# A change to a kernel

A Trainium2 kernel in raw Bass. Each change is traced through the code before it is run; then its result is given, and at the end why.

## The inputs

From the reference program:

~~~python
kernel_name = 'mk_cond_seq_d4_seqx_r2_28f49e'
~~~

The reference program's inputs, by name, type and shape:

~~~text
x: float32 [8, 512, 512]
cond_2048: float32 [8, 1024]
cond_1024: float32 [8, 512]
mask_BxS_ik0: int32 [8, 512]
mask_BxSx1_fk1: float32 [8, 512, 1]
mask_BxS_ff1: float32 [8, 512]
L0_cond_norm_scale: float32 [512]
L0_cond_norm_bias: float32 [512]
L0_cond_Wq: float32 [512, 512]
L0_cond_bq: float32 [512]
L0_cond_Wk: float32 [512, 512]
L0_cond_bk: float32 [512]
L0_cond_Wv: float32 [512, 512]
L0_cond_bv: float32 [512]
L0_cond_film_emb_W: float32 [1024, 1024]
L0_cond_film_emb_b: float32 [1024]
L0_cond_film_norm_scale: float32 [512]
L0_cond_film_norm_bias: float32 [512]
L0_cond_film_out_W: float32 [512, 512]
L0_cond_film_out_b: float32 [512]
L1_cond_ln_w: float32 [512]
L1_cond_ln_b: float32 [512]
L1_cond_Wq: float32 [512, 512]
L1_cond_bq: float32 [512]
L1_cond_Wk: float32 [512, 512]
L1_cond_bk: float32 [512]
L1_cond_Wv: float32 [512, 512]
L1_cond_bv: float32 [512]
L1_cond_W_emb: float32 [1024, 1024]
L1_cond_b_emb: float32 [1024]
L1_cond_ln2_w: float32 [512]
L1_cond_ln2_b: float32 [512]
L1_cond_W_out: float32 [512, 512]
L1_cond_b_out: float32 [512]
L2_cond_norm_w: float32 [512]
L2_cond_norm_b: float32 [512]
L2_cond_q_w: float32 [512, 512]
L2_cond_q_b: float32 [512]
L2_cond_k_w: float32 [512, 512]
L2_cond_k_b: float32 [512]
L2_cond_v_w: float32 [512, 512]
L2_cond_v_b: float32 [512]
L2_cond_emb_w: float32 [1024, 1024]
L2_cond_emb_b: float32 [1024]
L2_cond_sb_norm_w: float32 [512]
L2_cond_sb_norm_b: float32 [512]
L2_cond_out_w: float32 [512, 512]
L2_cond_out_b: float32 [512]
L3_cond_norm1_g: float32 [512]
L3_cond_norm1_b: float32 [512]
L3_cond_norm2_g: float32 [512]
L3_cond_norm2_b: float32 [512]
L3_cond_Wx: float32 [1024, 512]
L3_cond_bx: float32 [1024]
L3_cond_Wz: float32 [1024, 512]
L3_cond_bz: float32 [1024]
L3_cond_Wf: float32 [512, 1024]
L3_cond_bf: float32 [512]
L3_cond_Wada: float32 [1536, 1024]
L3_cond_bada: float32 [1536]
L3_cond_Wc1: float32 [1024, 1024]
L3_cond_bc1: float32 [1024]
L3_cond_Wc2: float32 [1024, 1024]
L3_cond_bc2: float32 [1024]
L3_cond_Wdbc1: float32 [96, 1024]
L3_cond_Wdt1: float32 [1024, 64]
L3_cond_bdt1: float32 [1024]
L3_cond_Alog1: float32 [1024, 16]
L3_cond_Dp1: float32 [1024]
L3_cond_Wdbc2: float32 [96, 1024]
L3_cond_Wdt2: float32 [1024, 64]
L3_cond_bdt2: float32 [1024]
L3_cond_Alog2: float32 [1024, 16]
L3_cond_Dp2: float32 [1024]
~~~

## The kernel

This version passes the check below. Parts that the changes do not touch are left out, as marked.

~~~python
import concourse.bass as bass
from concourse import mybir
from contextlib import ExitStack
F32 = mybir.dt.float32
I32 = mybir.dt.int32
ALU = mybir.AluOpType
ACT = mybir.ActivationFunctionType
AX = mybir.AxisListType
P = 128
B = 8
T = 512
D = 512
E = 1024
N = 16
R = 64
TT = T // P
DT = D // P
ET = E // P
# ... lines 19 to 21 left out
NW, NB, BQ, BK, FS, FH, N2W, N2B = range(8)
G2, B2, BX, BC, BZ, BDT, DPC = 0, 4, 8, 16, 32, 40, 56
class Stages:
    def __init__(self, plan):
        self.plan, self.first, self.by, self.per = plan, {}, [], {}
# ... lines 27 to 32 left out
    def full(self, b, name, k=0):
        return (b + 1) * self.n + self.first[name] + k + 1
    def drained(self, b, name, k=0):
        at = self.first[name] + k
        engine = self.by[at]
        return engine, (b + 1) * self.per[engine] + self.by[: at + 1].count(engine)
    def before(self, b, name, k, ring):
        at = self.first[name] + k - ring
# ... lines 41 to 45 left out
def absent(stages, eng, semaphore, by, b, first, n=1):
    plan = stages.plan
    at = [i[0] for i in plan].index(first)
# ... lines 49 to 51 left out
    before = (b + 1) * count(plan) + count(plan[:at])
    if not isinstance(before, int) or before > 0:
        eng.wait_ge(semaphore, before)
    eng.sem_inc(semaphore, count(plan[at:at + n]))
# ... lines 56 to 65 left out
def prologue(nc, sems, d, mod_all, banks):
    with ExitStack() as ctx:
        sb = lambda n, s, t=F32: ctx.enter_context(nc.sbuf_tensor("pro_" + n, s, t))
        sem = lambda n: sems.take("pro_" + n)
        cond = sb("cond", [B, E])
        ident = sb("ident", [P, P])
        silu_t = sb("silu_t", [P, ET, B])
        w_mod = [sb(f"w_mod{i}", [P, ET, 512]) for i in range(2)]
        cols = sb("cols", [P, 3, 8 * DT])
        raw = sb("raw", [P, 2 * DT, B])
# ... lines 76 to 88 stand in the diff
            @block.sync
            def _(sp):
                sp.dma_start(cond[:, :], d["cond"]).then_inc(loaded, 16)
                sp.dma_start(ident[:, :], d["ident"]).then_inc(loaded, 16)
                sp.dma_start(cols[:, :, :], d["att_cols"]).then_inc(loaded, 16)
                sp.dma_start(ada_bias[:, :, :].rearrange("b r n -> b (r n)"),
                             d["ada_rows"].broadcast_to([B, 5 * D])).then_inc(loaded, 16)
                sp.dma_start(wz[:, :, :], d["wz"].rearrange("(k p) n -> p k n", p=P)).then_inc(loaded, 16)
                for i, (w, c0) in enumerate(pieces):
                    if i >= 2:
# ... lines 99 to 115 stand in the diff
                for i in range(2):
                    sp.wait_ge(stored[i], 128)
            @block.scalar
            def _(act):
                act.wait_ge(loaded, 80)
                act.activation(cond[:, :], cond[:, :], ACT.Silu).then_inc(silu_ready, 1)
            @block.tensor
            def _(pe):
                pe.wait_ge(silu_ready, 1)
                for k in range(ET):
                    last = pe.transpose(banks[0][:, k * B:(k + 1) * B], cond[:, k * P:(k + 1) * P], ident[0:B, 0:B])
                last.then_inc(silu_t_full, 1)
                pe.wait_ge(silu_t_ready, 1)
                for i in range(9):
# ... lines 130 to 163 stand in the diff
                def step(ins):
                    ins.then_inc(mod_step, 1)
                    steps[0] += 1
                    dve.wait_ge(mod_step, steps[0])
                dve.wait_ge(silu_t_full, 1)
                dve.tensor_copy(silu_t[:, :, :].rearrange("p k b -> p (k b)"), banks[0][:, 0:ET * B]
# ... lines 170 to 193 stand in the diff
                step(dve.tensor_tensor(ada_bias[:, 1, :], ada_bias[:, 1, :], ada[:, 0, :], ALU.add))
                step(dve.tensor_tensor(ada[:, 0, :], ada[:, 1, :], ada_bias[:, 0, :], ALU.mult))
                step(dve.tensor_copy(ada[:, 1, :], ada_bias[:, 1, :]))
                dve.sem_inc(ada_ready, 1)
# ... lines 198 to 208 stand in the diff
    dh = D // H
    linear = layer < 2
    if linear:
# ... lines 212 to 217 left out
    def bank_of(name, k):
        if linear:
            return banks[(st.first[name] + k) % 8]
        return banks[(4 if name in ("V", "YT", "K", "Q") else 0) + k]
    pre = f"l{layer}_"
# ... lines 223 to 225 left out
    with ExitStack() as ctx:
        sb = lambda n, s, t=F32: ctx.enter_context(nc.sbuf_tensor(pre + n, s, t))
        sem = lambda n: sems.take(pre + n)
        w = [sb(f"w{i}", [P, DT, D]) for i in range(4)]
        cols = sb("cols", [P, 8 * DT])
        rows = sb("rows", [P, 3, D])
        ident = sb("ident", [P, P])
        block_mask = sb("block_mask", [P, P])
        minus_half = sb("minus_half", [P, TT])
        keep_in = sb("keep_in", [P, B * TT], I32 if layer == 0 else F32)
# ... lines 236 to 240 left out
        xn = sb("xn", [P, TT, D])
        xn_t = sb("xn_t", [P, DT, T])
        k_t = sb("k_t", [P, DT, T])
        v_tm = sb("v_tm", [P, TT, D])
# ... lines 245 to 255 left out
        if linear:
            k_tm, q_tm, y = (sb(n, [P, TT, D]) for n in ("k_tm", "q_tm", "y"))
            h_t = sb("h_t", [P, DT, T])
            attn = sb("attn", [P, DT, P])
        else:
            prob = sb("prob", [P, 2 * HG, T])
            prob_t = sb("prob_t", [P, 2, HG, TT, T])
# ... lines 263 to 270 stand in the diff
        psum_full = sem("psum_full")
        drained = {"act": sem("act_drained"), "dve": sem("dve_drained")}
        mask_ready, stats_ready, mv_ready = sem("mask_ready"), sem("stats_ready"), sem("mv_ready")
# ... lines 274 to 290 left out
        def batches(eng, body):
            with eng.Fori(0, B // 2 - 1) as pair:
# ... lines 293 to 373 left out
        def attention_dve(dve, b):
            def scores(g):
                for i in range(HG):
# ... lines 377 to 380 left out
                    dve.sem_inc(passed, 1)
# ... lines 382 to 384 left out
            def y_copy(quad):
                dve.wait_ge(pv_done, b * NG + quad + 1)
                dve.tensor_copy(y_t[:, quad, :], banks[6 + quad % 2][:, :]).then_inc(y_drained, 1)
            scores(0)
            for g in range(TT * NG):
                if g + 1 < TT * NG:
                    scores(g + 1)
                for i in range(HG):
# ... lines 393 to 396 left out
                    dve.tensor_copy(prob_t[:, (g // TT) % 2, i, :, (g % TT) * P:(g % TT + 1) * P],
                                    banks[4 + u % 2][:, :].rearrange("p (m n) -> p m n", m=TT)).then_inc(pt_ready, 1)
# ... lines 399 to 404 left out
            for t in range(TT):
                dve.wait_ge(psum_full, st.full(b, "YT", t))
                dve.tensor_tensor(y[:, t, :].rearrange("p (h e) -> p h e", e=dh),
                                  bank_of("YT", t)[:, :].rearrange("p (h e) -> p h e", e=dh),
                                  q_sum[:, t, :].unsqueeze(2).broadcast_to([P, H, dh]), ALU.mult
                                  ).then_inc(drained["dve"], 1)
            dve.wait_ge(*wait_drained(b, "YT", TT - 1))
        with nc.Block() as block:
            @block.sync
# ... lines 414 to 432 stand in the diff
                        sp.wait_ge(xb_ready, b + 1)
                        sp.sem_inc(passed, 1)
                        sp.wait_ge(mask_ready, b + 2)
                        sp.sem_inc(passed, 1)
                        load(b + 2, j)
                    sp.wait_ge(out_ready, (b + 1) * TT)
                    sp.sem_inc(passed, 1)
                    sp.dma_start(x_out[b].rearrange("(t p) n -> p t n", p=P), out[j][:, :, :]
                                 ).then_inc(x_stored[j], 16)
                with sp.Fori(0, B // 2 - 1) as pair:
                    for j in range(2):
                        body(pair * 2 + j, pair, j, True)
                for j in range(2):
                    body(B - 2 + j, B // 2 - 1, j, False)
                for j in range(2):
                    sp.wait_ge(x_stored[j], B // 2 * 16 + 16)
            @block.gpsimd
# ... lines 450 to 456 stand in the diff
                    pool.tensor_scalar(rstd[:, :], mv[:, :, 1], EPS, 0.0, ALU.add, ALU.add).then_inc(var_ready, 1)
                    pool.wait_ge(var_ready, b + 1)
                    pool.tensor_tensor(rstd[:, :], rstd[:, :], minus_half[:, :], ALU.pow).then_inc(rstd_ready, 1)
                    pool.wait_ge(x_stored[j], pair * 16 + 16)
                    pool.sem_inc(passed, 1)
                    pool.wait_ge(xn_ready, (b + 1) * TT)
                    pool.tensor_tensor(out[j][:, :, :], x[j][:, :, :],
                                       rows[:, 2, :].unsqueeze(1).broadcast_to([P, TT, D]), ALU.add
                                       ).then_inc(xb_ready, 1)
                def body(b, pair, j, last):
# ... lines 467 to 469 left out
                    pool.sem_inc(passed, 1)
                    pool.tensor_scalar(y_rstd[:, :], y_mv[:, :, 1], EPS, 0.0, ALU.add, ALU.add).then_inc(y_var_ready, 1)
                    pool.wait_ge(y_var_ready, b + 1)
                    pool.tensor_tensor(y_rstd[:, :], y_rstd[:, :], minus_half[:, :], ALU.pow).then_inc(y_rstd_ready, 1)
                norms(0, 0, 0)
# ... lines 475 to 481 stand in the diff
                    act.activation(out, bank_of(name, k)[:, :], func, **kw).then_inc(drained["act"], 1)
                def next_norms(b):
                    for k in range(DT):
                        drain(b, "T", k, xn_t[:, k, :], ACT.Identity, scale=col(NW, k), bias=col(NB, k))
                def next_k(b):
                    for k in range(DT):
                        drain(b, "K", k, k_t[:, k, :], ACT.Identity, bias=col(BK, k))
                def next_q(b):
                    for k in range(DT):
                        drain(b, "Q", k, q_t[:, k, :], ACT.Identity, bias=col(BQ, k))
                def next_exps(b):
                    act.wait_ge(k_max_ready, 2 * (b + 2))
                    for k in range(DT):
                        act.activation(k_t[:, k, :], k_t[:, k, :], ACT.Exp, bias=k_max[:, k:k + 1],
                                       accum_out=k_sum[:, k:k + 1]).then_inc(k_exp_ready, 1)
                    for t in range(TT):
                        act.wait_ge(q_sub_ready, (b + 1) * TT + t + 1)
                        act.activation(q_tm[:, t, :], q_tm[:, t, :], ACT.Exp).then_inc(q_exp_ready, 1)
                def body(b, pair, j, last):
# ... lines 501 to 513 left out
                    for k in range(DT):
                        drain(b, "TY", k, h_t[:, k, :], ACT.Silu,
                              scale=mod_all["gain"][:, layer, k, bass.ds(b, 1)],
                              bias=mod_all["shift"][:, layer, k, bass.ds(b, 1)])
# ... lines 518 to 530 left out
                    next_exps(-1)
                else:
                    next_q(-1)
# ... lines 534 to 545 stand in the diff
                        project(pe, b, "Q", xn_t, wq)
                    else:
                        project_t(pe, b, "Q", wq)
                def body(b, pair, j, last):
                    project(pe, b, "V", xn_t, wv)
                    if linear:
                        pe.wait_ge(k_norm_ready if layer == 0 else k_exp_ready, (b + 1) * DT)
# ... lines 553 to 557 left out
                        for g in range(DT):
                            wait_bank(pe, b, "A", g)
                            for t in range(TT):
                                k_part, v_part = (i[:, t, g * P:(g + 1) * P] for i in (k_tm, v_tm))
                                lhs_t, rhs = (v_part, k_part) if layer == 0 else (k_part, v_part)
# ... lines 563 to 586 left out
                    pe.wait_ge(*wait_drained(b, "TY", DT - 1))
                    project(pe, b, "O", h_t, wo)
                first = [i[0] for i in plan].index("T")
# ... lines 590 to 602 stand in the diff
                    dve.tensor_copy(keep[:, :], keep_in[:, :]).then_inc(const_ready, 1)
                dve.wait_ge(const_ready, 1)
                col = lambda v, k: cols[:, v * DT + k:v * DT + k + 1]
                def norm_stats(b, src, out, agg, stats_sem, agg_sem):
                    for t in range(TT):
                        dve.bn_stats(out[:, t, :], src[:, t, :]).then_inc(stats_sem, 1)
                    for t in range(TT):
                        dve.wait_ge(stats_sem, b * TT + t + 1)
                        dve.sem_inc(passed, 1)
                        dve.bn_aggr(agg[:, t, :], out[:, t, :]).then_inc(agg_sem, 1)
                def mask(b, pair, j):
                    dve.wait_ge(mask_loaded[j], pair * 16 + 16)
                    if layer == 0:
# ... lines 616 to 620 left out
                def norms(b, pair, j):
                    if linear:
                        mask(b, pair, j)
# ... lines 624 to 626 left out
                    if not isinstance(b, int) or b > 0:
                        dve.wait_ge(psum_full, st.full(b - 2, "T", DT - 1))
# ... lines 629 to 631 left out
                def next_k(b):
                    dve.wait_ge(mask_ready, b + 3)
                    for k in range(DT):
                        dve.wait_ge(psum_full, st.full(b, "K", k))
                        dve.scalar_tensor_tensor(k_t[:, k, :], bank_of("K", k)[:, :], col(BK, k), mask_add[:, :],
                                                 ALU.add, ALU.add).then_inc(drained["dve"], 1)
# ... lines 638 to 642 left out
                def next_q(b):
                    for t in range(TT):
                        dve.wait_ge(psum_full, st.full(b, "Q", t))
# ... lines 646 to 653 left out
                def body(b, pair, j, last):
# ... lines 655 to 673 left out
                    if linear:
# ... lines 675 to 681 left out
                        for g in range(DT):
                            dve.wait_ge(psum_full, st.full(b, "A", g))
                            if layer == 0:
                                ins = dve.tensor_tensor(attn[:, g, :], bank_of("A", g)[:, 0:P], block_mask[:, :],
                                                        ALU.mult)
                            else:
                                ins = dve.scalar_tensor_tensor(attn[:, g, :], bank_of("A", g)[:, 0:P],
# ... lines 689 to 713 left out
                    for t in range(TT):
                        dve.wait_ge(psum_full, st.full(b, "O", t))
# ... lines 716 to 727 left out
def ssm_layer(nc, sems, d, mod_all, banks, x_in, x_out):
# ... lines 729 to 739 left out
    GE = 4
# ... lines 741 to 744 left out
    SCANNED = 2 + GE
    BUILT = {"Z1": 0, "MX": 1, "Z0": 2}
    with ExitStack() as ctx:
        sb = lambda n, s, t=F32: ctx.enter_context(nc.sbuf_tensor("ssm_" + n, s, t))
        sem = lambda n: sems.take("ssm_" + n)
        ident = sb("ident", [P, P])
        w_ring = [sb(f"w_ring{i}", [P, DT, P]) for i in range(2)]
        w_out = sb("w_out", [P, ET, D])
        w_dbc = sb("w_dbc", [P, 2, ET, R + 2 * N])
        w_dt = sb("w_dt", [R, 2, E])
        neg_a = sb("neg_a", [P, 2, ET, N])
        bf_row = sb("bf_row", [P, D])
        ada = sb("ada", [P, 3, D])
        gate = sb("gate", [P, D])
# ... lines 759 to 761 left out
        state = [work[:, 2 + i] for i in range(2)]
        skip, xs, xn = work[:, 0], work[:, 1], work[:, 2]
        x = sb("x", [P, TT, D])
        xn_t = sb("xn_t", [P, DT, T])
# ... lines 766 to 771 stand in the diff
        b_rows = sb("b_rows", [P, 2, CH, T])
        dbc_t = sb("dbc_t", [R + 2 * N, T])
        dbc_tm = sb("dbc_tm", [P, TT, R + 2 * N])
# ... lines 775 to 780 left out
        cols = mod_all["ssm_cols"]
        bzc = mod_all["bzc"]
        w_loaded, const_ready, passed = sem("w_loaded"), sem("const_ready"), sem("passed")
# ... lines 784 to 787 left out
        full = sem("full")
        drained = {"act": sem("act_drained"), "dve": sem("dve_drained")}
# ... lines 790 to 796 left out
        da_ready, dbu_ready, scanned, turned, added = sem("da_ready"), sem("dbu_ready"), sem("scanned"), sem("turned"), sem("added")
        silu_ready, gated, out_ready = sem("silu_ready"), sem("gated"), sem("out_ready")
# ... lines 799 to 816 left out
        with nc.Block() as block:
            @block.sync
            def _(sp):
                sp.dma_start(ident[:, :], d["ident"]).then_inc(w_loaded, 16)
                sp.dma_start(w_dbc[:, :, :, :], d["wdbcT"].rearrange("s (k p) n -> p s k n", p=P)).then_inc(w_loaded, 16)
                sp.dma_start(w_dt[:, :, :], d["wdtT"].rearrange("s r n -> r s n")).then_inc(w_loaded, 16)
                sp.dma_start(neg_a[:, :, :, :].rearrange("p s k n -> p (s k n)"), d["alog"]).then_inc(w_loaded, 16)
                sp.dma_start(bf_row[:, :], d["bf_row"].broadcast_to([P, D])).then_inc(w_loaded, 16)
                def load_x(b):
                    sp.dma_start(x[:, :, :], x_in[b].rearrange("(t p) n -> p t n", p=P)).then_inc(x_loaded, 16)
                    sp.dma_start(ada[:, :, :].rearrange("p r n -> p (r n)"),
                                 d["ada_d"][bass.ds(b, 1), :].broadcast_to([P, 3 * D])).then_inc(ada_loaded, 16)
                def store_resid(b):
                    sp.wait_ge(resid_ready, (b + 1) * 3)
                    sp.sem_inc(passed, 1)
                    sp.dma_start(d["resid_d"][b].rearrange("(t p) n -> p t n", p=P), x[:, :, :]
                                 ).then_inc(resid_stored, 16)
                def store_b(b, s, count):
                    sp.wait_ge(*wait_drained(b, f"DBC{s}", 0))
                    sp.sem_inc(passed, 1)
# ... lines 837 to 889 left out
            def _(pool):
# ... lines 891 to 900 left out
                def norms(b):
                    rsqrt(b, mv, rstd, mv_ready, var_ready, rstd_ready)
                    rsqrt(b, mv2, rstd2, mv2_ready, var2_ready, rstd2_ready)
                    rows = lambda row: row.unsqueeze(1).broadcast_to([P, TT, D])
# ... lines 905 to 928 left out
                def body(b, first, last):
                    pool.wait_ge(resid_ready, (b + 1) * 3)
                    pool.wait_ge(full, st.full(b - 1, "T", DT - 1))
                    direction(b, 0)
                    if not last:
# ... lines 934 to 936 left out
                        pool.wait_ge(full, st.full(b, "T", DT - 1))
# ... lines 938 to 942 left out
            def _(act):
                act.wait_ge(w_loaded, 5 * 16)
                flat = neg_a[:, :, :, :].rearrange("p s k n -> p (s k n)")
                act.activation(flat, flat, ACT.Exp).then_inc(const_ready, 1)
                act.wait_ge(const_ready, 1)
                act.activation(flat, flat, ACT.Copy, scale=-1.0).then_inc(const_ready, 1)
                act.wait_ge(const_ready, 2)
                def drain(b, name, k, out, func, bank=None, **kw):
                    act.wait_ge(full, st.full(b, name, k))
# ... lines 952 to 958 left out
                def drain_tile(b, name, m, j, following):
# ... lines 960 to 966 left out
                    else:
                        drain(b, name, m, out, ACT.Identity, bank=j, bias=bias)
# ... lines 969 to 972 left out
                def norms(b):
                    for k in range(DT):
                        drain(b, "T", k, xn_t[:, k, :], ACT.Identity, scale=cols[:, G2 + k:G2 + k + 1],
                              bias=cols[:, B2 + k:B2 + k + 1])
                def softplus(index, direct=False):
                    for m in range(ET):
                        i = index * ET + m
                        act.wait_ge(soft_in, i + 1)
                        act.activation(soft[:, m % 2, :], soft[:, m % 2, :], ACT.Exp).then_inc(soft_out, 1)
                        act.wait_ge(soft_out, 2 * i + 1)
                        act.activation(soft[:, m % 2, :], soft[:, m % 2, :], ACT.Ln, bias=1.0).then_inc(soft_out, 1)
                        if direct:
                            act.activation(y_sum[:, m, :], z[0][:, m, :], ACT.Copy,
                                           scale=cols[:, DPC + m:DPC + m + 1]).then_inc(u_used[0], 1)
                def unit(b, s, g, name, following=None):
                    def part(i):
                        for j in range(2):
                            for r in range(2):
                                n = i * 4 + (2 * j + r)
# ... lines 992 to 999 stand in the diff
                    act.wait_ge(delta_ready, (b * 2 + s + 1) * ET)
                    if name == "Z1":
# ... lines 1002 to 1010 left out
                def deltas(b, sums):
                    sums()
                    if not isinstance(b, int) or b >= 0:
# ... lines 1014 to 1021 left out
                def body(b, first, last):
                    act.wait_ge(dbu_ready, SPARE + b * STEPS)
                    unit(b, 0, 0, "Z1", "MX")
                    act.wait_ge(full, st.full(b, "Y00", 0))
                    unit(b, 0, 1, "MX", None if last else "Z0")
                    act.wait_ge(*wait_drained(b, "MX", ET - 1))
                    for m in range(ET):
                        act.activation(mx[:, m, :], mx[:, m, :], ACT.Silu).then_inc(silu_ready, 1)
# ... lines 1030 to 1045 left out
            def _(pe):
                pe.sem_inc(turned, 1)
                pe.wait_ge(w_loaded, 5 * 16)
# ... lines 1049 to 1051 left out
                def products(b, name, k, pairs, rows_out=P):
# ... lines 1053 to 1056 left out
                    last.then_inc(full, 1)
                def norms(b):
                    pe.wait_ge(xn2_ready, (b + 2) * TT)
                    for k in range(DT):
# ... lines 1061 to 1063 left out
                        last.then_inc(full, 1)
# ... lines 1065 to 1186 left out
            def _(dve):
# ... lines 1188 to 1191 left out
                def norms(b, between=lambda: None):
# ... lines 1193 to 1204 left out
                    for t in range(TT):
                        dve.wait_ge(xn_ready, b * TT + t + 1)
                        dve.tensor_tensor(xs[:, t, :], xs[:, t, :], ada[:, 0, :], ALU.mult).then_inc(xs_ready, 1)
                    for t in range(TT):
                        dve.wait_ge(xs_ready, b * 2 * TT + t + 1)
                        dve.tensor_tensor(xs[:, t, :], xs[:, t, :], ada[:, 1, :], ALU.add).then_inc(xs_ready, 1)
# ... lines 1211 to 1213 left out
                    for t in range(TT):
                        dve.wait_ge(stats2_ready, b * TT + t + 1)
                        dve.sem_inc(passed, 1)
# ... lines 1217 to 1222 left out
                def dbc(b, s, stored):
                    dve.wait_ge(full, st.full(b, f"DBC{s}", 0))
# ... lines 1225 to 1227 left out
                def dbc_turned(b, s):
                    dve.wait_ge(full, st.full(b, f"TC{s}", 0))
                    dve.tensor_copy(dbc_tm[:, :, :].rearrange("p t n -> p (t n)"),
                                    bank_of(f"TC{s}", 0)[:, 0:TT * 96]).then_inc(drained["dve"], 1)
                def direct():
                    for m in range(ET):
                        dp = cols[:, DPC + ET + m:DPC + ET + m + 1]
                        dve.scalar_tensor_tensor(y_sum[:, m, :], z[1][:, m, :], dp, y_sum[:, m, :],
                                                 ALU.mult, ALU.add).then_inc(u_used[1], 1)
                def softplus(b, s, index):
# ... lines 1238 to 1241 left out
                    for m in range(ET):
                        dve.wait_ge(full, st.full(b, f"DL{s}", m))
# ... lines 1244 to 1251 left out
                        dve.tensor_scalar(soft[:, m % 2, :], delta[:, m, :], SP_CAP, None, ALU.min
# ... lines 1253 to 1255 left out
                def output(b, t):
# ... lines 1257 to 1259 left out
                    dve.wait_ge(full, st.full(b, f"O{t}", 0))
# ... lines 1261 to 1263 left out
                    dve.tensor_tensor(x[:, t, :], x[:, t, :], soft[:, t % 2, :], ALU.add).then_inc(out_ready, 1)
                def unit(b, s, g, first=False):
                    order = slice(None, None, -1 if s else 1)
                    def scan(step, j):
# ... lines 1268 to 1274 stand in the diff
                        start = isinstance(n, int) and n == 0
                        for t in range(TT):
                            dve.wait_ge(turned, 1 + step * TT + t + 1)
                            at = slice(n + R + N, n + R + N + 1) if isinstance(n, int) else bass.ds(n + (R + N), 1)
                            c = dbc_tm[:, t, at]
                            if start:
                                ins = dve.tensor_scalar(acc[:, t, :], banks[2 + t][:, :], c, None, ALU.mult)
                            else:
                                dve.wait_ge(added, step * TT + t + 1)
                                ins = dve.scalar_tensor_tensor(acc[:, t, :], banks[2 + t][:, :], c, acc[:, t, :],
                                                               ALU.mult, ALU.add)
                            ins.then_inc(added, 1)
# ... lines 1287 to 1289 left out
                    add(base, 0)
                    if (s, g) == (0, 0):
                        for n in range(2, N, 2):
                            scan(base + n, 0)
                            add(base + n - 1, n - 1)
# ... lines 1295 to 1312 left out
                def sums(b, s, g):
                    for e in range(GE):
                        dve.wait_ge(full, st.full(b, f"Y{s}{g}", e))
                        dve.tensor_tensor(y_sum[:, g * GE + e, :], bank_of(f"Y{s}{g}", e)[:, :],
                                          y_sum[:, g * GE + e, :], ALU.add).then_inc(drained["dve"], 1)
                def gating(b, g):
                    dve.wait_ge(*wait_drained(b, f"Y1{g}", GE - 1))
                    for m in range(g * GE, (g + 1) * GE):
                        dve.wait_ge(silu_ready, b * ET + m + 1)
# ... lines 1322 to 1367 left out
def program(nc, d, out):
    with ExitStack() as ctx:
        banks = [ctx.enter_context(nc.psum_tensor(f"bank{i}", [P, 512], F32)) for i in range(8)]
        sb = lambda n, s: ctx.enter_context(nc.sbuf_tensor(n, s, F32))
        mod_all = {"gain": sb("gain", [P, 3, DT, B]), "shift": sb("shift", [P, 3, DT, B]),
                   "ssm_cols": sb("ssm_cols", [P, 72]), "bzc": sb("bzc", [P, 16])}
# ... lines 1374 to 1395 left out
def kernel(**inputs):
# ... lines 1397 to 1400 left out
    col = lambda a: a.reshape(-1, P).T
# ... lines 1402 to 1450 left out
~~~

## The check

Each version is built for the chip and then run in the instruction-level simulator with its race detector on. The run must end, and the outputs must be finite and agree with the reference within bounds. A version can fail by a data race, a semaphore race, a deadlock, NaN or inf, wrong values, a read of memory that it has not written, or a refusal by the build. The simulator fills memory that was never written with NaN and refuses most reads of bytes that still belong to an earlier tile.

## Change 1, to the kernel above

~~~diff
--- before.py
+++ after.py
@@ -76,13 +76,18 @@
         ada_bias = sb("ada_bias", [B, 5, D])
         ada = sb("ada", [B, 3, D])
         wz = sb("wz", [P, ET, D])
-        wc = sb("wc", [P, ET, E])
+        wc = [sb(f"wc{s}", [P, ET, E]) for s in range(2)]
+        rows = [sb(f"rows{i}", [B, 512]) for i in range(2)]
+        bias_row = sb("bias_row", [1, 2, E])
         fused = [sb(f"fused{i}", [P, D]) for i in range(2)]
         loaded, stored = sem("loaded"), [sem(f"stored{i}") for i in range(2)]
         w_loaded = [sem(f"w_loaded{i}") for i in range(2)]
-        wc_loaded, silu_ready, silu_t_full, silu_t_ready = sem("wc"), sem("silu"), sem("silu_t_full"), sem("silu_t")
+        wc_loaded = [sem(f"wc_loaded{s}") for s in range(2)]
+        silu_ready, silu_t_full, silu_t_ready = sem("silu"), sem("silu_t_full"), sem("silu_t")
         full, drained, mod_step, ada_ready = sem("full"), sem("drained"), sem("mod_step"), sem("ada_ready")
         fused_full, fused_ready = sem("fused_full"), sem("fused_ready")
+        cols_full, cols_read = sem("cols_full"), sem("cols_read")
+        bias_full, bias_ready, bias_cols = sem("bias_full"), sem("bias_ready"), sem("bias_cols")
         pieces = [(d["mod_w"][l], 512 * h) for l in range(3) for h in range(2)]
         pieces += [(d["ada_wT"], 512 * h) for h in range(3)]
         with nc.Block() as block:
@@ -99,17 +104,15 @@
                         sp.wait_ge(full, i - 1)
                     sp.dma_start(w_mod[i % 2][:, :, :], w[:, c0:c0 + 512].rearrange("(k p) n -> p k n", p=P)
                                  ).then_inc(w_loaded[i % 2], 16)
-                sp.dma_start(wc[:, :, :], d["wcT"][0].rearrange("(k p) n -> p k n", p=P)).then_inc(wc_loaded, 16)
+                for s in range(2):
+                    sp.dma_start(wc[s][:, :, :], d["wcT"][s].rearrange("(k p) n -> p k n", p=P)
+                                 ).then_inc(wc_loaded[s], 16)
                 for s in range(2):
                     for m in range(DT * 2):
                         i = s * 8 + m
                         sp.wait_ge(fused_ready, i + 1)
                         sp.dma_start(d["wzc"][s, (m // 2) * P:(m // 2 + 1) * P, (m % 2) * 512:(m % 2 + 1) * 512],
                                      fused[i % 2][:, :]).then_inc(stored[i % 2], 16)
-                    if s == 0:
-                        sp.wait_ge(fused_full, 9)
-                        sp.dma_start(wc[:, :, :], d["wcT"][1].rearrange("(k p) n -> p k n", p=P)
-                                     ).then_inc(wc_loaded, 16)
                 sp.wait_ge(ada_ready, 1)
                 sp.dma_start(d["ada_d"], ada[:, :, :].rearrange("b r n -> b (r n)")).then_inc(loaded, 16)
                 sp.wait_ge(loaded, 96)
@@ -130,34 +133,42 @@
                     pe.wait_ge(w_loaded[i % 2], 16 * (i // 2 + 1))
                     if i >= 2:
                         pe.wait_ge(drained, i - 1)
-                    bank = banks[1 + i % 2]
-                    if i < 6:
+                    for k in range(ET):
+                        last = pe.matmul(banks[1 + i % 2][0:B, :], silu_t[:, k, :], w_mod[i % 2][:, k, :],
+                                         start=(k == 0), stop=(k == ET - 1))
+                    last.then_inc(full, 1)
+                    if 1 <= i <= 6:
+                        pe.wait_ge(drained, i)
+                        if i >= 3:
+                            pe.wait_ge(cols_read, i - 2)
                         for m in range(4):
-                            for k in range(ET):
-                                last = pe.matmul(bank[:, m * B:(m + 1) * B], w_mod[i % 2][:, k, m * P:(m + 1) * P],
-                                                 silu_t[:, k, :], start=(k == 0), stop=(k == ET - 1))
-                    else:
-                        for k in range(ET):
-                            last = pe.matmul(bank[0:B, :], silu_t[:, k, :], w_mod[i % 2][:, k, :],
-                                             start=(k == 0), stop=(k == ET - 1))
-                    last.then_inc(full, 1)
+                            last = pe.transpose(banks[6 + (i - 1) % 2][:, m * B:(m + 1) * B],
+                                                rows[(i - 1) % 2][:, m * P:(m + 1) * P], ident[0:B, 0:B])
+                        last.then_inc(cols_full, 1)
                 for s in range(2):
-                    pe.wait_ge(wc_loaded, 16 * (s + 1))
+                    pe.wait_ge(wc_loaded[s], 16)
                     for m in range(8):
                         i = s * 8 + m
                         if i >= 2:
                             pe.wait_ge(fused_ready, i - 1)
                         for k in range(ET):
                             last = pe.matmul(banks[3 + i % 2][:, :], wz[:, k, (m // 2) * P:(m // 2 + 1) * P],
-                                             wc[:, k, (m % 2) * 512:(m % 2 + 1) * 512],
+                                             wc[s][:, k, (m % 2) * 512:(m % 2 + 1) * 512],
                                              start=(k == 0), stop=(k == ET - 1))
                         last.then_inc(fused_full, 1)
+                    for h in range(2):
+                        if s == 1:
+                            pe.wait_ge(bias_ready, h + 1)
+                        for k in range(ET):
+                            last = pe.matmul(banks[1 + h][0:1, :], mod_all["ssm_cols"][:, BZ + k:BZ + k + 1],
+                                             wc[s][:, k, h * 512:(h + 1) * 512], start=(k == 0), stop=(k == ET - 1))
+                        last.then_inc(bias_full, 1)
+                pe.wait_ge(bias_ready, 4)
+                for s in range(2):
                     for m in range(ET):
-                        for k in range(ET):
-                            last = pe.matmul(banks[5][:, s * 8 + m:s * 8 + m + 1], wc[:, k, m * P:(m + 1) * P],
-                                             mod_all["ssm_cols"][:, BZ + k:BZ + k + 1],
-                                             start=(k == 0), stop=(k == ET - 1))
-                    last.then_inc(fused_full, 1)
+                        last = pe.transpose(banks[5][:, s * ET + m:s * ET + m + 1],
+                                            bias_row[:, s, m * P:(m + 1) * P], ident[0:1, 0:1])
+                last.then_inc(bias_cols, 1)
             @block.vector
             def _(dve):
                 steps = [0]
@@ -170,24 +181,31 @@
                                 ).then_inc(silu_t_ready, 1)
                 dve.wait_ge(loaded, 80)
                 col = lambda l, v: cols[:, l, v * DT:(v + 1) * DT].unsqueeze(2).broadcast_to([P, DT, B])
-                for l in range(3):
-                    for h, v in ((0, FS), (1, FH)):
-                        i = 2 * l + h
-                        dve.wait_ge(full, i + 1)
-                        ins = dve.tensor_tensor(raw[:, h * DT:(h + 1) * DT, :],
-                                                banks[1 + i % 2][:, 0:DT * B].rearrange("p (m b) -> p m b", b=B),
-                                                col(l, v), ALU.add)
-                        ins.then_inc(drained, 1)
-                        dve.wait_ge(drained, i + 1)
+                def modulation(i):
+                    l, h = i // 2, i % 2
+                    dve.wait_ge(cols_full, i + 1)
+                    dve.tensor_tensor(raw[:, h * DT:(h + 1) * DT, :],
+                                      banks[6 + i % 2][:, 0:DT * B].rearrange("p (m b) -> p m b", b=B),
+                                      col(l, (FS, FH)[h]), ALU.add).then_inc(cols_read, 1)
+                    dve.wait_ge(cols_read, i + 1)
+                    if h == 0:
+                        return
                     gain, shift = mod_all["gain"][:, l, :, :], mod_all["shift"][:, l, :, :]
                     step(dve.tensor_scalar(raw[:, 0:DT, :], raw[:, 0:DT, :], 1.0, None, ALU.add))
                     step(dve.tensor_tensor(gain, raw[:, 0:DT, :], col(l, N2W), ALU.mult))
                     step(dve.tensor_tensor(shift, raw[:, 0:DT, :], col(l, N2B), ALU.mult))
                     step(dve.tensor_tensor(shift, shift, raw[:, DT:2 * DT, :], ALU.add))
-                for h in range(3):
-                    dve.wait_ge(full, 7 + h)
-                    dve.tensor_tensor(ada[:, h, :], banks[1 + (6 + h) % 2][0:B, :], ada_bias[:, 2 + h, :], ALU.add
-                                      ).then_inc(drained, 1)
+                for i in range(9):
+                    dve.wait_ge(full, i + 1)
+                    if i < 6:
+                        if i >= 2:
+                            dve.wait_ge(cols_full, i - 1)
+                        dve.tensor_copy(rows[i % 2][:, :], banks[1 + i % 2][0:B, :]).then_inc(drained, 1)
+                    else:
+                        dve.tensor_tensor(ada[:, i - 6, :], banks[1 + i % 2][0:B, :], ada_bias[:, i - 4, :], ALU.add
+                                          ).then_inc(drained, 1)
+                    if 1 <= i <= 6:
+                        modulation(i - 1)
                 dve.wait_ge(drained, 9)
                 step(dve.tensor_scalar(ada[:, 1, :], ada[:, 1, :], 1.0, None, ALU.add))
                 step(dve.tensor_tensor(ada_bias[:, 1, :], ada_bias[:, 1, :], ada[:, 1, :], ALU.mult))
@@ -198,11 +216,15 @@
                 for s in range(2):
                     for m in range(8):
                         i = s * 8 + m
-                        dve.wait_ge(fused_full, s * 9 + m + 1)
+                        dve.wait_ge(fused_full, i + 1)
                         if i >= 2:
                             dve.wait_ge(stored[i % 2], 16 * (i // 2))
                         dve.tensor_copy(fused[i % 2][:, :], banks[3 + i % 2][:, :]).then_inc(fused_ready, 1)
-                dve.wait_ge(fused_full, 18)
+                    for h in range(2):
+                        dve.wait_ge(bias_full, s * 2 + h + 1)
+                        dve.tensor_copy(bias_row[:, s, h * 512:(h + 1) * 512], banks[1 + h][0:1, :]
+                                        ).then_inc(bias_ready, 1)
+                dve.wait_ge(bias_cols, 1)
                 dve.tensor_tensor(mod_all["bzc"][:, :], banks[5][:, 0:16], mod_all["ssm_cols"][:, BC:BC + 16], ALU.add)
 def attention_layer(nc, sems, d, mod_all, banks, layer, x_in, x_out):
     H = (16, 8, 16)[layer]
@@ -263,8 +285,9 @@
             y_t = sb("y_t", [P, DT, T])
             y, h_t = prob[:, 0:TT, :], prob[:, TT:2 * TT, :]
             s_max = sb("s_max", [P, TT * H])
-        w_loaded, const_ready, passed = sem("w_loaded"), sem("const_ready"), sem("passed")
+        const_loaded, const_ready, passed = sem("const_loaded"), sem("const_ready"), sem("passed")
         half_ready = sem("half_ready")
+        w_ready = [sem(f"w_ready{i}") for i in range(4)]
         x_loaded = [sem(f"x_loaded{j}") for j in range(2)]
         mask_loaded = [sem(f"mask_loaded{j}") for j in range(2)]
         x_stored = [sem(f"x_stored{j}") for j in range(2)]
@@ -414,19 +437,19 @@
             def _(sp):
                 for j in range(2):
                     sp.sem_inc(x_stored[j], 16)
-                for i in range(4):
-                    sp.dma_start(w[i][:, :, :], d["att_w"][layer, i].rearrange("(k p) n -> p k n", p=P)
-                                 ).then_inc(w_loaded, 16)
-                sp.dma_start(cols[:, :], d["att_cols"][:, layer, :]).then_inc(w_loaded, 16)
+                sp.dma_start(cols[:, :], d["att_cols"][:, layer, :]).then_inc(const_loaded, 16)
                 sp.dma_start(rows[:, :, :].rearrange("p r n -> p (r n)"),
-                             d["att_rows"][layer:layer + 1, :].broadcast_to([P, 3 * D])).then_inc(w_loaded, 16)
-                sp.dma_start(ident[:, :], d["ident"]).then_inc(w_loaded, 16)
-                sp.dma_start(block_mask[:, :], d["block_masks"][:, 1 if dh == 64 else 0, :]).then_inc(w_loaded, 16)
-                sp.dma_start(keep_in[:, :], d[f"mask{layer}_t"]).then_inc(w_loaded, 16)
+                             d["att_rows"][layer:layer + 1, :].broadcast_to([P, 3 * D])).then_inc(const_loaded, 16)
+                sp.dma_start(ident[:, :], d["ident"]).then_inc(const_loaded, 16)
+                sp.dma_start(block_mask[:, :], d["block_masks"][:, 1 if dh == 64 else 0, :]).then_inc(const_loaded, 16)
+                sp.dma_start(keep_in[:, :], d[f"mask{layer}_t"]).then_inc(const_loaded, 16)
                 def load(b, j):
                     sp.dma_start(x[j][:, :, :], x_in[b].rearrange("(t p) n -> p t n", p=P)).then_inc(x_loaded[j], 16)
                     sp.dma_start(mask_in[j][:, :], d[f"mask{layer}"][b].broadcast_to([P, T])).then_inc(mask_loaded[j], 16)
                 load(0, 0)
+                for i in (1, 0, 2, 3):
+                    sp.dma_start(w[i][:, :, :], d["att_w"][layer, i].rearrange("(k p) n -> p k n", p=P)
+                                 ).then_inc(w_ready[i], 16)
                 load(1, 1)
                 def body(b, pair, j, more):
                     if more:
@@ -450,7 +473,7 @@
             def _(pool):
                 pool.memset(minus_half[:, :], -0.5).then_inc(half_ready, 1)
                 pool.wait_ge(half_ready, 1)
-                pool.wait_ge(w_loaded, 9 * 16)
+                pool.wait_ge(const_loaded, 5 * 16)
                 def norms(b, pair, j):
                     pool.wait_ge(mv_ready, (b + 1) * TT)
                     pool.sem_inc(passed, 1)
@@ -475,7 +498,7 @@
                 batches(pool, body)
             @block.scalar
             def _(act):
-                act.wait_ge(w_loaded, 9 * 16)
+                act.wait_ge(const_loaded, 5 * 16)
                 col = lambda v, k: cols[:, v * DT + k:v * DT + k + 1]
                 def drain(b, name, k, out, func, **kw):
                     act.wait_ge(psum_full, st.full(b, name, k))
@@ -534,12 +557,14 @@
                 batches(act, body)
             @block.tensor
             def _(pe):
-                pe.wait_ge(w_loaded, 9 * 16)
+                pe.wait_ge(const_loaded, 5 * 16)
                 wq, wk, wv, wo = w
                 def next_k(b):
                     pe.wait_ge(xn_ready, (b + 2) * TT)
                     transposes(pe, b, "T", xn)
                     pe.wait_ge(*wait_drained(b, "T", DT - 1))
+                    if isinstance(b, int) and b < 0:
+                        pe.wait_ge(w_ready[1], 16)
                     project_t(pe, b, "K", wk)
                 def next_q(b):
                     if linear:
@@ -590,13 +615,16 @@
                 absent(st, pe, psum_full, "pe", -1, plan[0][0], first)
                 next_k(-1)
                 absent(st, pe, psum_full, "pe", -1, "TY", 1)
+                pe.wait_ge(w_ready[0], 16)
                 next_q(-1)
                 absent(st, pe, psum_full, "pe", -1, "O", 1)
+                for i in (2, 3):
+                    pe.wait_ge(w_ready[i], 16)
                 batches(pe, body)
             @block.vector
             def _(dve):
                 dve.sem_inc(mask_ready, 1)
-                dve.wait_ge(w_loaded, 9 * 16)
+                dve.wait_ge(const_loaded, 5 * 16)
                 if layer == 0:
                     dve.tensor_scalar(keep[:, :], keep_in[:, :], 1.0, None, ALU.not_equal).then_inc(const_ready, 1)
                 else:
@@ -766,6 +794,7 @@
         z = [sb(f"z{s}", [P, ET, T]) for s in range(2)]
         delta = sb("delta", [P, ET, T])
         soft = sb("soft", [P, 2, T])
+        decay = [banks[e] if e < 2 else sb(f"decay{e}", [P, T]) for e in range(GE)]
         mx = sb("mx", [P, ET, T])
         y_sum = sb("y_sum", [P, ET, T])
         acc = sb("acc", [P, TT, GE * P])
@@ -992,8 +1021,8 @@
                                 rate = slice(n, n + 1) if isinstance(n, int) else bass.ds(n, 1)
                                 for e in range(GE):
                                     at = (b * STEPS + (s * 2 + g) * N + n) * GE + e
-                                    act.wait_ge(scanned, SCANNED - 2 + at + 1)
-                                    act.activation(banks[e % 2][:, :], delta[:, g * GE + e, :], ACT.Exp,
+                                    act.wait_ge(scanned, SCANNED - GE + at + 1)
+                                    act.activation(decay[e][:, :], delta[:, g * GE + e, :], ACT.Exp,
                                                    scale=neg_a[:, s, g * GE + e, rate]).then_inc(da_ready, 1)
                             if name:
                                 drain_tile(b, name, i * 2 + j, j, following)
@@ -1268,7 +1297,7 @@
                         dve.wait_ge(dbu_ready, SPARE + step + 1)
                         for e in range(GE):
                             dve.wait_ge(da_ready, step * GE + e + 1)
-                            dve.tensor_tensor_scan(state[j][:, e, order], banks[e % 2][:, order],
+                            dve.tensor_tensor_scan(state[j][:, e, order], decay[e][:, order],
                                                    d_bu[j][:, e, order], 0.0, ALU.mult, ALU.add
                                                    ).then_inc(scanned, 1)
                     def add(step, n):
~~~

### Trace

1. The hunks in order.
 - Prologue allocation: `wc` becomes two buffers. `rows` (two [8,512]) and `bias_row` [1,2,1024] are new. `wc_loaded` becomes a pair, and `cols_full`, `cols_read`, `bias_full`, `bias_ready`, `bias_cols` are new.
 - Prologue SP: both `wc` loads are issued up front. The wait on `fused_full` 9 and the reload go.
 - Prologue PE: all nine pieces use `silu_t` as stationary, into banks 1/2. Transposes of `rows` go to banks 6/7. The bias product becomes a row in banks 1/2, then is transposed into bank 5.
 - Prologue DVE: `modulation(i)`, a nine-trip loop, new `fused_full` counts, `bias_row` copies.
 - Attention: `w_loaded` splits into `const_loaded` (5 DMAs) and `w_ready[0..3]`. Loads are reordered and the waits move.
 - SSM: `decay` ring of four (banks 0, 1 and two SBUF tensors). ACT's wait becomes `SCANNED - GE + at + 1`, and the scan reads `decay[e]`.

2. Prologue space. `wc` is 2 x 32 KiB, `w_mod` 32, `wz` 16, `ada_bias` 10, `bias_row` 8, `ada` 6, and `cond`, `rows`, `fused` 4 each. With about 1.5 KiB of small ones this is near 150 KiB. The Trainium skill's SBUF page gives about 208 KiB usable, so it fits.

3. Modulation product. The old output was [128, m*B+b]. The new one is [8,512] = `silu_t[:,k,:]`.T @ `w_mod`, summed over k, so row b, column m*128+p. The transpose of `rows[...][:, m*P:(m+1)*P]` (8 by 128) with `ident[0:B,0:B]` gives [128,8] at columns m*8, which is the old layout. All operands start at partition 0, and the output is fp32 in PSUM. `ident` is loaded before `silu_ready`, since ACT waits `loaded` 80.

4. Does the PE/DVE loop deadlock or overwrite?
 - Trip 0: PE makes `full`=1. DVE copies bank 1 to `rows[0]`, `drained`=1.
 - Trip 1: PE writes bank 2, `full`=2, waits `drained` 1, transposes `rows[0]` into bank 6, `cols_full`=1. DVE waits `full` 2, copies `rows[1]`, then `modulation(0)` waits `cols_full` 1.
 - Trip 2: PE waits `drained` 1 for bank 1, then `drained` 2, and transposes `rows[1]` into bank 7. DVE waits `cols_full` 1 before rewriting `rows[0]`.
 - Trip 3: PE waits `cols_read` 1 before bank 6 is rewritten; that is `modulation(0)`'s read.
 - Trip 6: PE waits `drained` 6 and `cols_read` 4, `cols_full`=6. DVE adds ada from bank 1 and runs `modulation(5)` on `cols_full` 6.
 - Trips 7 and 8 have no transpose. `drained` ends at 9, matching `dve.wait_ge(drained, 9)`.

 Every wait's producer precedes it on the other engine without needing that engine's later trip.

5. `raw`: is it read or overwritten unordered? `modulation` waits `cols_read` i+1 after its write. The four readers are each closed by `step`, so `modulation(2l+2)` rewrites the first half only after they finish. `(FS, FH)[h]` and `ada_bias[:, i - 4, :]` (rows 2..4) match the old indices. The w_mod ring still has `sp.wait_ge(full, i - 1)`, and `full` still means that the readers of that slot have finished.

6. Removed wc reload. `wc[1]` is its own buffer, so the dropped `fused_full` 9 protected nothing else. Each `wc_loaded[s]` counts one DMA, wait 16. `fused_full` is now incremented 16 times, and DVE waits i+1, so the old gap of one per s is gone on both sides.

7. Bias path. Could PE write bank 1 while DVE still reads ada from it? The s=0 bias follows `wait_ge(fused_ready, 6)`. DVE issues those copies after waiting `drained` 9, so banks 1 and 2 are free. For s=1, `bias_ready` h+1 guards the same bank. DVE at s=0 waits `bias_full` 1 and 2 after fused copy 7; PE reaches these needing only `fused_ready` 6. PE's i=10 needs `fused_ready` 9, which follows the s=0 bias copies, whose inputs are already issued. No cycle. Then `bias_ready` 4 precedes the sixteen [1,128] to [128,1] transposes. `bias_row` is fully written by four copies, and column s*8+m of bank 5 is what the `bzc` add expects. DVE waits `bias_cols` 1 on the last; the skill's TensorE page says matmuls complete in program order. The PSUM page warns that a first matmul clears bits over the bank, but nothing accumulates in bank 5 and each bias chain is alone in its bank. The loader of `ssm_cols` is left out; it was read at the same place after s=0's fused tiles before.

8. Attention waits. `cols`, `rows`, `ident`, `block_mask` and `keep_in` are five DMAs on `const_loaded`, waited at 80 by Pool, ACT, PE and DVE. Weights are read by PE: `wk` after `w_ready[1]` inside `next_k(-1)`, `wq` after `w_ready[0]`, `wv` and `wo` after `w_ready[2]` and `[3]` ahead of `batches`. A Fori `b` is no int and later b are nonnegative, so the guard runs once, before the first read. All weights come before `load(1, 1)`. A left-out line still naming `w_loaded` would fail, but none is visible.

9. SSM ring. The old wait was at+5 for a ring of two, meaning scan at-2 done, so scan x completes at count 6+x+1 and the pre-count is 6 = `SCANNED`. The new wait is at+3, which is 6+(at-4)+1, scan at-4. For at=0..3 the values are 3..6, met by the pre-count; at=4 needs 7, the first scan of `decay[0]`; for at=5 it is 8. A middle trip, at=102 (e=2): wait 105 means scan 98, also e=2. Exact. `da_ready` still counts one per activation, so the scan reads a freshly written tile, SBUF ones included.

10. Do banks 0/1 lose protection from other users? `drain_tile(b, name, i * 2 + j, j, following)` drains a PE tile from bank 6 or 7 between steps. The exponentials go to `decay[e]` (banks 0, 1 and two SBUF tensors), so they cannot overwrite the tile. PE's wait is left out. In the old layout bank j's final decay use was e=2+j of that step; now it is e=j. At unit starts ACT still waits `delta_ready` or `Y00`. The weaker scan wait for e=0 reaches only the previous step's e=0, the real last user of bank 0 among decays. How PE orders the other stages on banks 6 and 7 is left out.

11. New scan operands: `decay[2]`, `decay[3]` and `d_bu` are both SBUF from partition 0, so the VectorE page's quadrant hang does not apply. Reversed `order` applies to [P,512] as before.

12. SSM space grows by 4 KiB. Visible tensors with a four-part `work` come to about 193 KiB plus 4 KiB per `CH`. `CH` and the left-out tensors keep the total from being formed, so the margin is an open risk. The semaphore total is likewise not formable.

13. Weighing: no printed line gives a fault. The riskiest new access is ACT's rewrite of `decay[e]` with the loosened wait, closed by `SCANNED - GE + at + 1` equalling scan at-4. The remaining doubts are SBUF room in the SSM stage and the unseen PE waits. The forecast is a pass.

Verdict before the run: it passes the check (chance of passing: 80 in 100).

### Result

The version passed the check.

## Why change 1 passed

A near version failed with a semaphore race:

~~~text
SemaphoreRace: PE (I-268) waits for semaphore $106 pro_wc >= 16, which can be met by SP (I-90) (incremented it to 16) and also by SP (I-91) (incremented it to 32): on hardware the wait may pass after either.
~~~

From that version to this one (the hunks that bear on the fault; 10 others are left out):

~~~diff
--- before.py
+++ after.py
@@ -83,5 +83,6 @@
         loaded, stored = sem("loaded"), [sem(f"stored{i}") for i in range(2)]
         w_loaded = [sem(f"w_loaded{i}") for i in range(2)]
-        wc_loaded, silu_ready, silu_t_full, silu_t_ready = sem("wc"), sem("silu"), sem("silu_t_full"), sem("silu_t")
+        wc_loaded = [sem(f"wc_loaded{s}") for s in range(2)]
+        silu_ready, silu_t_full, silu_t_ready = sem("silu"), sem("silu_t_full"), sem("silu_t")
         full, drained, mod_step, ada_ready = sem("full"), sem("drained"), sem("mod_step"), sem("ada_ready")
         fused_full, fused_ready = sem("fused_full"), sem("fused_ready")
@@ -106,5 +107,5 @@
                 for s in range(2):
                     sp.dma_start(wc[s][:, :, :], d["wcT"][s].rearrange("(k p) n -> p k n", p=P)
-                                 ).then_inc(wc_loaded, 16)
+                                 ).then_inc(wc_loaded[s], 16)
                 for s in range(2):
                     for m in range(DT * 2):
@@ -146,5 +147,5 @@
                         last.then_inc(cols_full, 1)
                 for s in range(2):
-                    pe.wait_ge(wc_loaded, 16 * (s + 1))
+                    pe.wait_ge(wc_loaded[s], 16)
                     for m in range(8):
                         i = s * 8 + m
~~~

The likeliest break is the pair of `wc` loads. The change removes `sp.wait_ge(fused_full, 9)` and issues both loads back to back, so both DMAs can be in flight at once. It holds because each has its own semaphore: `.then_inc(wc_loaded[s], 16)` meets `pe.wait_ge(wc_loaded[s], 16)`, and no other increment can satisfy that wait.

The near version put both loads on one `wc_loaded` and waited `16 * (s + 1)`. Its message names `pro_wc >= 16` on PE (I-268), met by SP (I-90) or by SP (I-91). The rule is in the message and in the Trainium skill's DMA page: two DMAs in flight on one semaphore can fill the count before either has fully landed, so PE could read a `wc[0]` not fully loaded. A chip run of it is not run.

In the kernel before the change the shared semaphore was safe: the second load followed `fused_full` 9, which PE reached only after its own wait for 16. The attention loads avoid the same trap, with one `w_ready[i]` per weight and a wait for the whole sum `5 * 16` on `const_loaded`.

The trace in hindsight. The forecast was right. Step 6 decided it: "Each `wc_loaded[s]` counts one DMA, wait 16". One statement there is false: "the dropped `fused_full` 9 protected nothing else". That wait also held the second increment of the shared `wc_loaded` behind PE's wait for 16, and the new pair of semaphores replaces it. Step 13 then ranked the `decay` rewrite as riskiest. Steps 9 (the pre-count of 6, inferred from the old wait), 10 (PE's waits), 7 (the loader of `ssm_cols`) and 12 (`CH`) rest on left-out lines. The pass settles, for the checker, the space and semaphore doubts of step 12 and the bank doubt of step 10.

To carry over. When a change issues two DMAs together that were once separated by a wait, check that each partial wait has its own semaphore, or that it waits for the full sum of all DMAs on it, save those ordered after the wait or after the increments that it counts.
